# A change to a kernel

A Trainium2 kernel in raw Bass. Each change is traced through the code before it is run; then its result is given, and at the end why.

## The inputs

From the reference program:

~~~python
kernel_name = 'mk_xattn_ffn_d1_seqx_r2_861f9f'
~~~

The reference program's inputs, by name, type and shape:

~~~text
x: float32 [2, 2048, 512]
ctx_1024: float32 [2, 77, 512]
L0_xattn_Wq: float32 [512, 512]
L0_xattn_bq: float32 [512]
L0_xattn_Wk: float32 [512, 512]
L0_xattn_bk: float32 [512]
L0_xattn_Wv: float32 [512, 512]
L0_xattn_bv: float32 [512]
L0_xattn_Wo: float32 [512, 512]
L0_xattn_bo: float32 [512]
L0_ffn_w_gate: float32 [1408, 512]
L0_ffn_w_up: float32 [1408, 512]
L0_ffn_w_down: float32 [512, 1408]
~~~

## The kernel

This version passes the check below. Parts that the changes do not touch are left out, as marked.

~~~python
from collections import namedtuple
from contextlib import ExitStack
import numpy as np
import concourse.bass as bass
from concourse import mybir
F32 = mybir.dt.float32
F32R = mybir.dt.float32r
BF16 = mybir.dt.bfloat16
I16 = mybir.dt.int16
ACT = mybir.ActivationFunctionType
ALU = mybir.AluOpType
AX = mybir.AxisListType
P = 128
B, SEQ, E = 2, 2048, 512
CTX = 77
HEADS, HD = 16, 32
FF = 1408
EC = E // P
FC = FF // P
T = B * SEQ // P
# ... lines 21 to 36 left out
BLK = 16
# ... lines 38 to 42 left out
ULP_SHIFT = 2.0 ** 22
ULP_FLOOR = 1.5 * ULP_SHIFT
RING = 5
GU_N = 352
GU = FF // GU_N
HQ_GROUPS = [(0, 4), (4, 8), (8, FC)]
SC = FC + EC
SB = SC * P // BLK
def valid(t):
    return not isinstance(t, int) or 0 <= t < T
def reached(value):
    return not isinstance(value, int) or value > 0
# ... lines 55 to 60 left out
        self.cols = slice(lo, hi)
        self.blocks = slice(lo and lo // BLK, hi and hi // BLK)
ALL = Part()
class Quant:
    def __init__(self, ctx, nc, name, n):
        nb = n // BLK
        sb = lambda s, shape, dt=F32: ctx.enter_context(nc.sbuf_tensor(f"{name}_{s}", shape, dt))
        sem = lambda s: ctx.enter_context(nc.semaphore(f"{name}_{s}"))
        self.amax, self.scale = sb("amax", [P, nb]), sb("scale", [P, nb])
        self.inv, self.ninv = sb("inv", [P, nb]), sb("ninv", [P, nb])
        self.z, self.magic = sb("z", [P, n]), sb("magic", [P, n], BF16)
        self.amax_ready, self.scale_ready = sem("amax_ready"), sem("scale_ready")
        self.inv_ready, self.ninv_ready = sem("inv_ready"), sem("ninv_ready")
        self.z_ready, self.shifted_ready = sem("z_ready"), sem("shifted_ready")
        self.magic_ready, self.sum_ready, self.grid_ready = sem("magic_ready"), sem("sum_ready"), sem("grid_ready")
    def block_max(self, v, src, part=ALL):
        v.tensor_reduce(self.amax[:, part.blocks], blocks(src[:, part.cols]), AX.X, ALU.max,
                        apply_absolute_value=True).then_inc(self.amax_ready, 1)
    def block_scale(self, v, done, factor=1.0 / QMAX, part=ALL):
        v.wait_ge(self.amax_ready, done)
        v.tensor_scalar(self.scale[:, part.blocks], self.amax[:, part.blocks], factor, TINY,
                        ALU.mult, ALU.max).then_inc(self.scale_ready, 1)
    def invert(self, v, done, part=ALL):
        v.wait_ge(self.scale_ready, done)
        v.reciprocal(self.inv[:, part.blocks], self.scale[:, part.blocks]).then_inc(self.inv_ready, 1)
    def negate(self, v, done, factor=1.0, part=ALL):
        v.wait_ge(self.inv_ready, done)
        v.tensor_scalar(self.ninv[:, part.blocks], self.inv[:, part.blocks], factor, -TIES_DOWN,
                        ALU.mult, ALU.mult).then_inc(self.ninv_ready, 1)
    def divide(self, v, done, src, part=ALL):
        v.wait_ge(self.ninv_ready, done)
        v.tensor_tensor(blocks(self.z[:, part.cols]), blocks(src[:, part.cols]), bcast(self.ninv[:, part.blocks], BLK),
                        ALU.mult).then_inc(self.z_ready, 1)
    def shift(self, s, done, part=ALL):
        s.wait_ge(self.z_ready, done)
        s.activation(self.magic[:, part.cols], self.z[:, part.cols], ACT.Copy, scale=ULP_SHIFT).then_inc(self.shifted_ready, 1)
    def make_magic(self, v, done, part=ALL):
        v.wait_ge(self.shifted_ready, done)
        magic = self.magic[:, part.cols].bitcast(I16)
        v.tensor_scalar(magic, magic, EXP_MASK, HALF_BIT, ALU.bitwise_and, ALU.bitwise_or).then_inc(self.magic_ready, 1)
    def add_magic(self, v, done, part=ALL):
        v.wait_ge(self.magic_ready, done)
        v.scalar_tensor_tensor(out=self.z[:, part.cols], in0=self.magic[:, part.cols], scalar=ULP_FLOOR,
                               in1=self.z[:, part.cols], op0=ALU.max, op1=ALU.add).then_inc(self.sum_ready, 1)
    def take_magic(self, v, done, part=ALL):
        v.wait_ge(self.sum_ready, done)
        v.scalar_tensor_tensor(out=self.z[:, part.cols], in0=self.magic[:, part.cols], scalar=ULP_FLOOR,
                               in1=self.z[:, part.cols], op0=ALU.max, op1=ALU.subtract).then_inc(self.grid_ready, 1)
    def rescale(self, v, done, out, part=ALL):
        v.wait_ge(self.grid_ready, done)
# ... lines 111 to 123 left out
class Setup:
    def __init__(self, nc):
        with ExitStack() as sctx:
            def row(*tiles):
                sctx.enter_context(nc.sbuf_tensor(f"kept_{tiles[0][0]}", [P, KEPT], F32))
                made = [sctx.enter_context(nc.sbuf_tensor(name, shape, F32)) for name, shape in tiles]
                used = sum(int(np.prod(shape[1:])) for _, shape in tiles)
                sctx.enter_context(nc.sbuf_tensor(f"left_{tiles[0][0]}", [P, ROOM - used], F32))
# ... lines 132 to 136 left out
class Shared:
    def __init__(self, ctx, nc):
        sb = lambda name, shape, dt=F32: ctx.enter_context(nc.sbuf_tensor(name, shape, dt))
        self.setup = Setup(nc)
        self.wguh, self.wgul = sb("wguh", [P, EC, 2 * FF], F32R), sb("wgul", [P, EC, 2 * FF], F32R)
# ... lines 142 to 148 left out
        self.quant = Quant(ctx, nc, "quant", E)
        self.xn_ps = ctx.enter_context(nc.psum_tensor("xn_ps", [P, 512], F32))
        self.x1_stored, self.wd_stored = ctx.enter_context(nc.semaphore("x1_stored")), ctx.enter_context(nc.semaphore("wd_stored"))
GU_PIECES = 2 * FC
PIECES = GU_PIECES + FC
class FfnInput:
    def __init__(self, ctx, nc, k):
        sb = lambda name, shape: ctx.enter_context(nc.sbuf_tensor(name, shape, F32))
        sem = lambda name: ctx.enter_context(nc.semaphore(name))
        self.k, self.quant = k, k.quant
# ... lines 159 to 165 left out
        self.xqT_done, self.xqh_ready, self.xql_ready = sem("xqT_done"), sem("xqh_ready"), sem("xql_ready")
# ... lines 167 to 172 left out
    def norm_stats(self, dve, t):
        dve.wait_ge(self.x1_loaded, 16 * (t + 1))
        dve.bn_stats(self.stats[:], self.x1(t)).then_inc(self.stats_ready, 1)
        dve.wait_ge(self.stats_ready, 1)
        dve.wait_ge(self.stats_ready, t + 1)
        dve.bn_aggr(self.mv[:], self.stats[:]).then_inc(self.mv_ready, 1)
    def scalars(self, pool, t):
        pool.wait_ge(self.mv_ready, t + 1)
        pool.tensor_tensor(self.nmean[:], self.mv[:, 0:1], self.k.minus_one[:], ALU.mult).then_inc(self.nmean_ready, 1)
        pool.tensor_tensor(self.veps[:], self.mv[:, 1:2], self.k.eps[:], ALU.add).then_inc(self.veps_ready, 1)
        pool.wait_ge(self.veps_ready, t + 1)
        if reached(t):
            pool.wait_ge(self.quant.ninv_ready, PIECES + t)
        pool.tensor_tensor(self.rstd[:], self.veps[:], self.k.half_neg[:], ALU.pow).then_inc(self.rstd_ready, 1)
        pool.wait_ge(self.rstd_ready, t + 1)
        pool.tensor_tensor(self.rstd_q[:], self.rstd[:], self.k.over_qmax[:], ALU.mult).then_inc(self.rstd_q_ready, 1)
    def centre(self, act, t):
        act.wait_ge(self.nmean_ready, t + 1)
        act.wait_ge(self.x1_loaded, 16 * (t + 1))
        if reached(t):
            act.wait_ge(self.quant.z_ready, PIECES + t)
        act.activation(self.k.xn[:], self.x1(t), ACT.Identity, bias=self.nmean[:, 0:1], scale=1.0).then_inc(self.xc_ready, 1)
    def block_max(self, dve, t):
        dve.wait_ge(self.xc_ready, t + 1)
        self.quant.block_max(dve, self.k.xn[:])
    def invert(self, dve, t):
        dve.wait_ge(self.rstd_q_ready, t + 1)
        self.quant.block_scale(dve, PIECES + t + 1, factor=self.rstd_q[:, 0:1])
        self.quant.invert(dve, PIECES + t + 1)
# ... lines 202 to 207 stand in the diff
        self.quant.rescale(dve, PIECES + t + 1, self.k.w_q[:]).then_inc(self.xq_ready, 1)
    def transpose(self, pe, t):
        pe.wait_ge(self.xq_ready, t + 1)
        if reached(t):
            pe.wait_ge(self.xql_ready, t)
        for c in range(EC):
            last = pe.transpose(self.k.xn_ps[:, c * P:(c + 1) * P], self.k.w_q[:, c * P:(c + 1) * P], self.k.ident[:])
        last.then_inc(self.xqT_done, 1)
    def high(self, act, t):
        act.wait_ge(self.xqT_done, t + 1)
        act.activation(self.k.xnh[:].rearrange("p c k -> p (c k)"), self.k.xn_ps[:], ACT.Copy).then_inc(self.xqh_ready, 1)
    def low(self, dve, t):
        dve.wait_ge(self.xqh_ready, t + 1)
        dve.tensor_tensor(self.k.xnl[:].rearrange("p c k -> p (c k)"), self.k.xn_ps[:],
                          self.k.xnh[:].rearrange("p c k -> p (c k)").bitcast(F32), ALU.subtract).then_inc(self.xql_ready, 1)
Parts = namedtuple("Parts", "sp pool pe act dve")
Over = namedtuple("Over", "q_done q_taken probsT_taken att_ready wo_done x1_ready xb_ready")
def attention(nc, keep, k, f, x, ctx_in, Wq, bq, Wk, bk, Wv, bv, Wo, bo, w_gate, w_up, w_down, x1_dram, wd_dram):
    with ExitStack() as ctx:
        sb = lambda name, shape, dt=F32: ctx.enter_context(nc.sbuf_tensor(name, shape, dt))
        ps = lambda name, shape: ctx.enter_context(nc.psum_tensor(name, shape, F32))
        sem = lambda name: keep.enter_context(nc.semaphore(name))
# ... lines 230 to 240 left out
        xin, xn, xnh, xnl, w_q, wquant, xn_ps = k.xin, k.xn, k.xnh, k.xnl, k.w_q, k.quant, k.xn_ps
# ... lines 242 to 305 left out
        def first_input(a, *tiles):
            return isinstance(a, int) and a - T + 1 in (tiles or (0, 1))
        def sp_part(sp):
# ... lines 309 to 317 left out
            def load_piece(n):
                if n >= 2:
                    sp.wait_ge(wquant.z_ready, n - 1)
# ... lines 321 to 330 left out
            def store_piece(n):
# ... lines 332 to 336 left out
                sp.dma_start(wd_dram[:, :, c, :], wd_out[:, c % 2].bitcast(F32)).then_inc(wd_stored, 16)
# ... lines 338 to 350 left out
            sp.dma_start(bv_all[:], bv.rearrange("(a n) -> a n", a=1).to_broadcast(bv_all.shape)).then_inc(bv_loaded, 16)
            sp.dma_start(bo_all[:], bo.rearrange("(a n) -> a n", a=1).to_broadcast(bo_all.shape)).then_inc(rows_loaded, 16)
# ... lines 353 to 368 left out
            for t in range(T):
                if t + 4 < PIECES:
# ... lines 371 to 376 left out
                if GU_PIECES <= t + 3 < PIECES:
                    store_piece(t + 3)
        def pool_part(pool):
# ... lines 380 to 389 left out
            def divide_piece(n):
                wquant.divide(pool, n + 1, w_in[:, n % 2, :])
# ... lines 392 to 395 left out
            def iteration(a, n, down=None):
# ... lines 397 to 399 left out
                if valid(a + 2):
# ... lines 401 to 426 left out
            row_scale(2)
            divide_piece(2)
            add_bias(1)
# ... lines 430 to 436 stand in the diff
                return max(0, min(n - EC, EC)) + max(0, n - 3 * EC)
            def weight_transposed(i):
                for d in range(EC):
# ... lines 440 to 488 left out
            def transpose_piece(n):
                pe.wait_ge(wq_ready, n + 1)
                if isinstance(n, int):
# ... lines 492 to 496 left out
                for c in range(4):
                    last = pe.transpose(xn_ps[:, c * P:(c + 1) * P], w_q[:, c * P:(c + 1) * P], ident[:])
# ... lines 499 to 515 left out
            def transpose_xn(t):
                pe.wait_ge(xn_ready, t + 1)
                if not isinstance(t, int) or t >= 2:
                    pe.wait_ge(wl_ready, t + 1 if not isinstance(t, int) else min(t + 1, PIECES))
                elif t == 1:
                    pe.wait_ge(wl_ready, 1)
                for c in range(EC):
                    last = pe.transpose(xn_ps[:, c * P:(c + 1) * P], xn[:, c * P:(c + 1) * P], ident[:])
# ... lines 524 to 566 left out
            def iteration(a, n, down=None):
# ... lines 568 to 579 left out
                if isinstance(a, int) and a == T:
                    first_gate(pe, 0)
                if isinstance(a, int) and a == T + 1:
                    first_gate(pe, 1)
                if valid(a - 2):
                    project_out(a - 2)
                if valid(a):
                    scores(a)
                if valid(a - 1):
                    probs_v(a - 1)
                if isinstance(a, int) and a == T:
# ... lines 591 to 593 left out
                if first_input(a, 0):
                    pe.wait_ge(wl_ready, PIECES)
# ... lines 596 to 613 left out
        def act_part(act):
            def att_high(t):
# ... lines 616 to 618 left out
                act.activation(ath[:].rearrange("p c k -> p (c k)"), w_ps[:], ACT.Copy).then_inc(ath_ready, 1)
            def q_copy(t):
# ... lines 621 to 623 left out
                act.activation(q[:], q_ps[:], ACT.Copy).then_inc(q_copied, 1)
            def piece_high(n, down):
                act.wait_ge(wT_done, n + 1)
                if down:
                    c = n - GU_PIECES
                    if isinstance(c, int) and c >= 2:
                        act.wait_ge(wd_stored, 16 * (c - 1))
                    if not isinstance(c, int):
                        act.wait_ge(wd_stored, 16 * (c - 1))
                    dst = wd_out[:, c % 2, 0, :].rearrange("p (c k) -> p c k", k=P)
                else:
                    dst = k.wguh[:, :, bass.ds(n * P, P)]
                act.activation(dst, xn_ps[:].rearrange("p (c k) -> p c k", k=P), ACT.Copy).then_inc(wh_ready, 1)
            def probs_copy(t):
                if reached(t):
                    act.wait_ge(pv_done, 2 * t)
                for bank in range(S_BANKS):
                    n0, n1 = 4 * bank, min(4 * bank + 4, 2 * PV_CHUNKS)
                    act.wait_ge(pT_done, S_BANKS * t + bank + 1)
                    act.activation(probsT[:, n0:n1, :].rearrange("p c k -> p (c k)"), s_ps[:, bank, 0:(n1 - n0) * P],
                                   ACT.Copy).then_inc(pT_ready, 1)
            def xn_high(t):
# ... lines 646 to 648 left out
                act.activation(xnh[:].rearrange("p c k -> p (c k)"), xn_ps[:], ACT.Copy).then_inc(xnh_ready, 1)
            def exps(t):
                if reached(t):
                    act.wait_ge(pT_done, S_BANKS * t)
                for bank in range(S_BANKS):
                    act.wait_ge(nsmax_ready, S_BANKS * t + bank + 1)
                    heads = range(bank * S_HEADS, min((bank + 1) * S_HEADS, HEADS))
                    for h in heads:
                        o = (h % S_HEADS) * CTX
                        last = act.activation(probs[:, h * CTX:(h + 1) * CTX], s_ps[:, bank, o:o + CTX], ACT.Exp,
                                              bias=nsmax[:, h:h + 1], scale=SCALE)
                    last.then_inc(probs_ready, 1)
            def iteration(a, n, down=None):
                down = n >= GU_PIECES if isinstance(n, int) else down
                if first_input(a, 0):
                    act.wait_ge(xnT_done, T)
# ... lines 665 to 670 stand in the diff
                    att_high(a - 2)
                if valid(a - 1):
# ... lines 673 to 679 stand in the diff
                if valid(a):
                    exps(a)
                if piece(n):
                    piece_high(n, down)
                if first_input(a, 0):
                    act.wait_ge(q_done, T)
                    f.high(act, 0)
            def weight_high(i):
                for n in range(i * EC, (i + 1) * EC):
                    act.wait_ge(wt_done, n + 1)
                    act.activation((wkt, wqh, wvt, woh)[i][:, n % EC, :], tp[:, n % TP, :], ACT.Copy).then_inc(wth_ready, 1)
# ... lines 691 to 693 left out
            wquant.shift(act, 1)
# ... lines 695 to 697 left out
            wquant.shift(act, 2)
# ... lines 699 to 702 left out
            wquant.shift(act, 3)
            piece_high(2, False)
            run(act, iteration, 1)
        def dve_part(dve):
            def att_low(t):
# ... lines 708 to 710 left out
                dve.tensor_tensor(atl[:].rearrange("p c k -> p (c k)"), w_ps[:],
                                  ath[:].rearrange("p c k -> p (c k)").bitcast(F32), ALU.subtract).then_inc(atl_ready, 1)
# ... lines 713 to 717 left out
            def xn_low(t):
                dve.wait_ge(xnh_ready, t + 1)
                dve.tensor_tensor(xnl[:].rearrange("p c k -> p (c k)"), xn_ps[:],
                                  xnh[:].rearrange("p c k -> p (c k)").bitcast(F32), ALU.subtract).then_inc(xnl_ready, 1)
# ... lines 722 to 749 left out
            def norm_stats(t):
                dve.wait_ge(x_loaded, 16 * (t + 1))
                dve.bn_stats(stats[:], xin[:, t % RING, :]).then_inc(stats_ready, 1)
                dve.wait_ge(stats_ready, 1)
                dve.wait_ge(stats_ready, t + 1)
                dve.bn_aggr(mv[:], stats[:]).then_inc(mv_ready, 1)
            def norm_apply(t):
# ... lines 757 to 759 left out
                dve.tensor_scalar(xn[:], xin[:, t % RING, :], mv[:, 0:1], rstd[:, 0:1],
                                  ALU.subtract, ALU.mult).then_inc(xn_ready, 1)
            def piece_low(n, down):
                dve.wait_ge(wh_ready, n + 1)
                if down:
                    c = n - GU_PIECES
                    high, low = (wd_out[:, c % 2, i, :].rearrange("p (c k) -> p c k", k=P) for i in range(2))
                else:
                    high, low = (w[:, :, bass.ds(n * P, P)] for w in (k.wguh, k.wgul))
                dve.tensor_tensor(low, xn_ps[:].rearrange("p (c k) -> p c k", k=P), high.bitcast(F32),
                                  ALU.subtract).then_inc(wl_ready, 1)
            def iteration(a, n, down=None):
                down = n >= GU_PIECES if isinstance(n, int) else down
                w = w_in[:, n % 2, :]
                u = a - T + 1
# ... lines 775 to 785 stand in the diff
                    wquant.block_scale(dve, n + 1)
                    wquant.invert(dve, n + 1)
                    wquant.negate(dve, n + 1)
                if valid(a):
                    q_bias(a)
# ... lines 791 to 799 stand in the diff
                    wquant.take_magic(dve, n + 1)
                if first_input(a):
                    wquant.take_magic(dve, PIECES + u + 1)
                if valid(a - 2):
                    residual(a - 2)
                if first_input(a):
                    if u == 0:
                        dve.wait_ge(wT_done, PIECES)
                    f.rescale(dve, u)
                if valid(a):
# ... lines 810 to 816 stand in the diff
                if valid(a + 2):
                    norm_apply(a + 2)
                if piece(n):
                    piece_low(n, down)
                if first_input(a, 0):
                    f.low(dve, 0)
# ... lines 823 to 847 left out
            def weight_low(i):
                hi, lo = ((wqh, wql), (woh, wol))[i // 2]
                for n in range(i * EC, (i + 1) * EC):
                    dve.wait_ge(wth_ready, n + 1)
                    dve.tensor_tensor(lo[:, n % EC, :], tp[:, n % TP, :], hi[:, n % EC, :].bitcast(F32),
                                      ALU.subtract).then_inc(wtl_ready, 1)
            def piece_scales(n):
                dve.wait_ge(piece_loaded, 16 * (n + 1))
                wquant.block_max(dve, w_in[:, n % 2, :])
# ... lines 857 to 859 left out
                wquant.invert(dve, n + 1)
                wquant.negate(dve, n + 1)
            def piece_rounded(n):
                wquant.make_magic(dve, n + 1)
                wquant.add_magic(dve, n + 1)
# ... lines 865 to 867 left out
            norm_stats(0)
# ... lines 869 to 872 left out
            norm_stats(1)
# ... lines 874 to 884 left out
            norm_stats(2)
# ... lines 886 to 893 left out
        over = Over(q_done, q_ready, pT_ready, att_ready, wo_done, x1_ready, xb_ready)
        return Parts(sp_part, pool_part, pe_part, act_part, dve_part), over
def feed_forward(nc, keep, k, f, over, x1_dram, wd_dram, st_dram, out):
    with ExitStack() as ctx:
        sb = lambda name, shape, dt=F32: ctx.enter_context(nc.sbuf_tensor(name, shape, dt))
        sem = lambda name: keep.enter_context(nc.semaphore(name))
# ... lines 900 to 902 left out
        wd = sb("wd", [P, 2, FC, E], F32R)
        hqf = sb("hqf", [P, FC, P])
        hqh, hql = sb("hqh", [P, FC, P], F32R), sb("hql", [P, FC, P], F32R)
        y = sb("y", [P, 2, E])
        hquant = Quant(ctx, nc, "hquant", FF)
        hg = sb("hg", [P, FF], BF16)
        hgt = sb("hgt", [P, FC, P], BF16)
        xgt = sb("xgt", [P, EC, P], BF16)
        xf = k.w_q[:].rearrange("p (c k) -> p c k", k=P)
        scale_cols = sb("scale_cols", [P, SB])
        scale_rows = sb("scale_rows", [SB, P])
        scale_wide = sb("scale_wide", [P, SC, P])
# ... lines 915 to 919 left out
        wd_loaded = sem("wd_loaded")
        xqh, xql, xquant = k.xnh, k.xnl, k.quant
        gate_done, up_done, silu_ready, hid_ready = (sem(n) for n in ("gate_done", "up_done", "silu_ready", "hid_ready"))
# ... lines 923 to 928 stand in the diff
        down_done, y_ready, y_stored = sem("down_done"), sem("y_ready"), sem("y_stored")
        x1_t = x1_dram.rearrange("(t p) d -> t p d", p=P)
        out_t = out.rearrange("b (t p) d -> (b t) p d", p=P)
        NG = len(HQ_GROUPS)
        END = T - 1
        lasth, lastl = (w[:, 0, 0:FF].rearrange("p (c k) -> p c k", k=P) for w in (k.wguh, k.wgul))
        FIRST_PART, LAST_PART = Part(None, 2 * GU_N), Part(2 * GU_N, None)
        def looped(t):
# ... lines 937 to 942 stand in the diff
            return isinstance(t, int) and t == END - 1
        LOOP_FROM, LOOP_TO = 4, T - 2
        MID = HQ_GROUPS[1][1]
        penh, penl = (w[:, 1, 0:FF].rearrange("p (c k) -> p c k", k=P) for w in (k.wguh, k.wgul))
        def high_of(t):
            return lasth if is_end(t) else penh if is_pen(t) else hqh[:]
        def low_of(t):
            return lastl if is_end(t) else penl if is_pen(t) else hql[:]
# ... lines 951 to 959 left out
        def attention_over(eng):
            eng.wait_ge(over.wo_done, T)
            eng.wait_ge(over.x1_ready, T)
            eng.wait_ge(over.xb_ready, T)
            eng.wait_ge(k.wd_stored, 16 * FC)
            eng.wait_ge(k.x1_stored, 16 * T)
        def first_gate(pe, c):
            if c == 0:
                pe.wait_ge(f.xqh_ready, 1)
                pe.wait_ge(f.xql_ready, 1)
# ... lines 970 to 972 left out
            cols = slice(c * GU_N, (c + 1) * GU_N)
            split_matmuls(pe, g_ps[:, c, 0:GU_N], [
                (xqh[:, d, :], xql[:, d, :], k.wguh[:, d, cols], k.wgul[:, d, cols]) for d in range(EC)
            ]).then_inc(gate_done, 1)
        def first_up(pe):
            cols = slice(FF, FF + GU_N)
            split_matmuls(pe, u_ps[:, 0, 0:GU_N], [
                (xqh[:, d, :], xql[:, d, :], k.wguh[:, d, cols], k.wgul[:, d, cols]) for d in range(EC)
            ]).then_inc(up_done, 1)
        def sp_part(sp):
            def store(t):
                sp.wait_ge(y_ready, t + 1)
                if reached(t):
                    sp.wait_ge(y_stored, 16 * t)
                sp.dma_start(out_t[t], y[:, t % 2, :]).then_inc(y_stored, 16)
            def scales_out(t):
                sp.wait_ge(rows_ready, t + 1)
                sp.dma_start(st_dram.rearrange("b (c k) -> (b c) k", k=P), scale_rows[:]).then_inc(rows_stored, 16)
            def grid_transposed(t):
                sp.wait_ge(hquant.grid_ready, t + 1)
                if reached(t):
                    sp.wait_ge(hqf_ready, t)
                sp.dma_start_transpose(hgt[:], hg[:]).then_inc(hgt_loaded, 16)
# ... lines 996 to 1013 stand in the diff
                    if a - 3 + RING < T:
                        f.load(sp, a - 3 + RING, x1_t[a - 3 + RING])
                if looped(a - 1):
# ... lines 1017 to 1053 stand in the diff
                pe.wait_ge(last_ready, 1 if g == 0 else 2)
                if g < 2:
                    pe.wait_ge(rows_ready, END)
                else:
                    pe.wait_ge(lastl_ready, g - 1)
                c0, c1 = HQ_GROUPS[g]
                for c in range(c0, c1):
                    transposed = pe.transpose(hq_ps[:, g % 2, c - c0, :], hquant.z[:, c * P:(c + 1) * P], ident[:])
                transposed.then_inc(lastT_done, 1)
            def down(t, c0=0, c1=FC):
                if c0 == 0:
                    if is_pen(t) or is_end(t):
                        pe.wait_ge(hid_ready, GU * T)
# ... lines 1067 to 1073 stand in the diff
                        pe.wait_ge(hql_ready, t + 1)
                high, low, total = high_of(t), low_of(t), sum_of(t)
                for g, (first, end) in enumerate(HQ_GROUPS):
                    for c in range(max(first, c0), min(end, c1)):
                        if is_end(t) and c == first:
                            pe.wait_ge(lasth_ready, g + 1)
                            pe.wait_ge(lastl_ready, g + 1)
                        pe.matmul(total, high[:, c, :], wd[:, 0, c, :], start=(c == 0), stop=False)
                        pe.matmul(total, high[:, c, :], wd[:, 1, c, :], start=False, stop=False)
                        summed = pe.matmul(total, low[:, c, :], wd[:, 0, c, :], start=False, stop=(c == FC - 1))
                if c1 == FC:
                    summed.then_inc(down_done, 1)
            def iteration(a):
                if valid(a) and reached(a):
                    gate(a, 0)
                    up(a, 0)
                if looped(a - 1):
                    scales_transposed(a - 1)
                if valid(a):
# ... lines 1093 to 1104 stand in the diff
            run(pe, iteration)
            last_transposed(0)
            down(END - 1, 0, MID)
            last_transposed(1)
            last_transposed(2)
            down(END - 1, MID, FC)
            down(END)
        def act_part(act):
            def silu_of_gate(t, c):
                if not reached(GU * t + c):
                    act.wait_ge(over.q_done, T)
                act.wait_ge(gate_done, GU * t + c + 1)
                if reached(GU * t + c - 1):
                    act.wait_ge(hid_ready, GU * t + c - 1)
# ... lines 1119 to 1134 stand in the diff
                    act.wait_ge(rows_stored, 16 * t)
                act.activation(scale_rows[:], hq_ps[0:SB, 0, 0, :], ACT.Copy).then_inc(rows_ready, 1)
            def hq_high(t):
                act.wait_ge(hqf_ready, t + 1)
                if is_pen(t):
# ... lines 1140 to 1145 stand in the diff
                c0, c1 = HQ_GROUPS[g]
# ... lines 1147 to 1171 stand in the diff
                    hquant.shift(act, T, FIRST_PART)
                if valid(a):
# ... lines 1174 to 1182 stand in the diff
            hquant.shift(act, T + 1, LAST_PART)
            last_high(1)
            last_high(2)
        def dve_part(dve):
            def gate_times_up(t, c):
                if not reached(GU * t + c):
                    dve.wait_ge(over.q_done, T)
                dve.wait_ge(silu_ready, GU * t + c + 1)
                dve.wait_ge(up_done, GU * t + c + 1)
                dve.tensor_tensor(hid[:, c * GU_N:(c + 1) * GU_N], u_ps[:, c % 2, 0:GU_N], silu[:, c % 2, :],
                                  ALU.mult).then_inc(hid_ready, 1)
            def grid(t):
                dve.wait_ge(hquant.sum_ready, t + 1)
                if reached(t):
                    dve.wait_ge(hgt_loaded, 16 * t)
                dve.scalar_tensor_tensor(out=hg[:], in0=hquant.magic[:], scalar=ULP_FLOOR, in1=hquant.z[:],
                                         op0=ALU.max, op1=ALU.subtract).then_inc(hquant.grid_ready, 1)
            def hq_full(t):
                dve.wait_ge(hgt_loaded, 16 * (t + 1))
                dve.wait_ge(wide_loaded, 16 * (P // BLK) * (t + 1))
                dve.tensor_tensor(hqf[:], hgt[:], scale_wide[:, 0:FC, :], ALU.mult).then_inc(hqf_ready, 1)
            def hq_low(t):
                dve.wait_ge(hqh_ready, t + 1)
                dve.tensor_tensor(low_of(t), hqf[:], high_of(t).bitcast(F32), ALU.subtract).then_inc(hql_ready, 1)
            def last_low(g):
                dve.wait_ge(lasth_ready, g + 1)
                c0, c1 = HQ_GROUPS[g]
                dve.tensor_tensor(lastl[:, c0:c1, :], hq_ps[:, g % 2, 0:c1 - c0, :], lasth[:, c0:c1, :].bitcast(F32),
                                  ALU.subtract).then_inc(lastl_ready, 1)
            def divide_last(part, done):
                hquant.block_scale(dve, done, part=part)
                hquant.invert(dve, done, part=part)
                hquant.negate(dve, done, part=part)
                hquant.divide(dve, done, hid[:], part)
            def round_last(part, done):
                hquant.make_magic(dve, done, part)
                hquant.add_magic(dve, done, part)
                hquant.take_magic(dve, done, part)
                hquant.rescale(dve, done, hquant.z[:], part).then_inc(last_ready, 1)
            def add_residual(t):
                dve.wait_ge(down_done, t + 1)
# ... lines 1224 to 1242 stand in the diff
                    if reached(a - 1):
                        dve.wait_ge(cols_ready, a - 1)
                    hquant.block_scale(dve, done)
                    hquant.invert(dve, done)
                    hquant.negate(dve, done)
                    hquant.divide(dve, done, hid[:])
                if looped(a - 2):
# ... lines 1250 to 1282 stand in the diff
                    hquant.block_max(dve, hid[:], FIRST_PART)
                    divide_last(FIRST_PART, T)
                    round_last(FIRST_PART, T)
# ... lines 1286 to 1295 stand in the diff
            hquant.block_max(dve, hid[:], LAST_PART)
            hq_low(END - 1)
            divide_last(LAST_PART, T + 1)
# ... lines 1299 to 1306 left out
def program(nc, x, ctx_in, Wq, bq, Wk, bk, Wv, bv, Wo, bo, w_gate, w_up, w_down, out):
    x1_dram = nc.dram_tensor("x1_dram", (B * SEQ, E), F32, kind="Internal").ap()
    wd_dram = nc.dram_tensor("wd_dram", (P, 2, FC, E), F32, kind="Internal").ap()
    st_dram = nc.dram_tensor("st_dram", (P // BLK, SC * P), F32, kind="Internal").ap()
    with ExitStack() as ctx:
        k = Shared(ctx, nc)
        f = FfnInput(ctx, nc, k)
        att, over = attention(nc, ctx, k, f, x, ctx_in, Wq, bq, Wk, bk, Wv, bv, Wo, bo, w_gate, w_up, w_down, x1_dram,
                              wd_dram)
        ffn, first_gate, first_up = feed_forward(nc, ctx, k, f, over, x1_dram, wd_dram, st_dram, out)
# ... lines 1317 to 1353 left out
~~~

## The check

Each version is built for the chip and then run in the instruction-level simulator with its race detector on. The run must end, and the outputs must be finite and agree with the reference within bounds. A version can fail by a data race, a semaphore race, a deadlock, NaN or inf, wrong values, a read of memory that it has not written, or a refusal by the build. The simulator fills memory that was never written with NaN and refuses most reads of bytes that still belong to an earlier tile.

## Change 1, to the kernel above

~~~diff
--- before.py
+++ after.py
@@ -202,6 +202,10 @@
     def divide(self, dve, t):
         self.quant.negate(dve, PIECES + t + 1, factor=self.rstd[:, 0:1])
         self.quant.divide(dve, PIECES + t + 1, self.k.xn[:])
+    def grid(self, dve, t):
+        dve.wait_ge(self.quant.sum_ready, PIECES + t + 1)
+        dve.scalar_tensor_tensor(out=self.quant.magic[:], in0=self.quant.magic[:], scalar=ULP_FLOOR, in1=self.quant.z[:],
+                                 op0=ALU.max, op1=ALU.subtract).then_inc(self.quant.grid_ready, 1)
     def rescale(self, dve, t):
         if reached(t):
             dve.wait_ge(self.xqT_done, t)
@@ -430,7 +434,7 @@
             add_bias(2)
             rescale_piece(2)
             run(pool, iteration, 1)
-            for t in range(2):
+            for t in range(3):
                 f.scalars(pool, t)
         def pe_part(pe, first_gate, first_up):
             def lows_of(n):
@@ -665,6 +669,8 @@
                     f.centre(act, 0)
                 if first_input(a, 1):
                     f.centre(act, 1)
+                if first_input(a, 2):
+                    f.centre(act, 2)
                 if valid(a):
                     q_copy(a)
                 if valid(a - 2):
@@ -673,7 +679,7 @@
                     probs_copy(a - 1)
                 if piece(n):
                     wquant.shift(act, n + 1)
-                if first_input(a):
+                if first_input(a, 0, 1, 2):
                     wquant.shift(act, PIECES + a - T + 2)
                 if valid(a + 1):
                     xn_high(a + 1)
@@ -775,11 +781,11 @@
                 if piece(n):
                     dve.wait_ge(piece_loaded, 16 * (n + 1))
                     wquant.block_max(dve, w)
-                if first_input(a):
+                if first_input(a, 0, 1, 2):
                     f.block_max(dve, u)
                 if valid(a - 2):
                     att_low(a - 2)
-                if first_input(a):
+                if first_input(a, 0, 1, 2):
                     f.invert(dve, u)
                     f.divide(dve, u)
                 if piece(n):
@@ -791,9 +797,11 @@
                 if piece(n):
                     wquant.make_magic(dve, n + 1)
                     wquant.add_magic(dve, n + 1)
-                if first_input(a):
+                if first_input(a, 0, 1, 2):
                     wquant.make_magic(dve, PIECES + u + 1)
                     wquant.add_magic(dve, PIECES + u + 1)
+                if first_input(a, 2):
+                    f.grid(dve, u)
                 if valid(a + 1):
                     xn_low(a + 1)
                 if piece(n):
@@ -810,7 +818,7 @@
                     score_max(a)
                 if valid(a + 2):
                     norm_stats(a + 2)
-                elif a - T + 2 in (0, 1):
+                elif a - T + 2 in (0, 1, 2):
                     f.norm_stats(dve, a - T + 2)
                 if valid(a - 1):
                     normalise_att(a - 1)
@@ -923,6 +931,7 @@
         cols_ready, rows_done, rows_ready = sem("cols_ready"), sem("rows_done"), sem("rows_ready")
         rows_stored, wide_loaded, hgt_loaded = sem("rows_stored"), sem("wide_loaded"), sem("hgt_loaded")
         xgt_loaded, xf_ready = sem("xgt_loaded"), sem("xf_ready")
+        x_wide_loaded, first_cols_ready = sem("x_wide_loaded"), sem("first_cols_ready")
         hqf_ready, hqh_ready, hql_ready = sem("hqf_ready"), sem("hqh_ready"), sem("hql_ready")
         last_ready, lastT_done, lasth_ready, lastl_ready = (sem(n) for n in (
             "last_ready", "lastT_done", "lasth_ready", "lastl_ready"))
@@ -937,6 +946,14 @@
             return not isinstance(t, int) or 0 <= t < END
         def direct(t):
             return not isinstance(t, int) or 2 <= t < T
+        def rounded(a):
+            if not isinstance(a, int):
+                return a + 2
+            return {0: 3, 1: None}.get(a, a + 2 if a + 2 < T else None)
+        def halves_of(t):
+            if isinstance(t, int) and t == 1:
+                return hqh[:, 0:EC, :], hql[:, 0:EC, :]
+            return xqh, xql
         def is_end(t):
             return isinstance(t, int) and t == END
         def is_pen(t):
@@ -996,18 +1013,22 @@
             def scales_in(t):
                 sp.wait_ge(rows_stored, 16 * (t + 1))
                 if reached(t):
-                    sp.wait_ge(hqf_ready, t)
                     sp.wait_ge(xf_ready, t)
                 for b in range(P // BLK):
-                    sp.dma_start(scale_wide[b * BLK:(b + 1) * BLK, :, :].rearrange("p c k -> p (c k)"),
-                                 st_dram[b:b + 1, :].to_broadcast([BLK, SC * P])).then_inc(wide_loaded, 16)
+                    sp.dma_start(scale_wide[b * BLK:(b + 1) * BLK, FC:SC, :].rearrange("p c k -> p (c k)"),
+                                 st_dram[b:b + 1, FC * P:SC * P].to_broadcast([BLK, EC * P])).then_inc(x_wide_loaded, 16)
+                if reached(t):
+                    sp.wait_ge(hqf_ready, t)
+                for b in range(P // BLK):
+                    sp.dma_start(scale_wide[b * BLK:(b + 1) * BLK, 0:FC, :].rearrange("p c k -> p (c k)"),
+                                 st_dram[b:b + 1, 0:FC * P].to_broadcast([BLK, FC * P])).then_inc(wide_loaded, 16)
             def x_transposed(t):
                 sp.wait_ge(xquant.grid_ready, PIECES + t + 1)
                 if reached(t - 2):
                     sp.wait_ge(xf_ready, t - 2)
                 sp.dma_start_transpose(xgt[:], xquant.magic[:]).then_inc(xgt_loaded, 16)
             attention_over(sp)
-            sp.dma_start(wd[:].bitcast(F32), wd_dram).then_inc(wd_loaded, 16)
+            sp.dma_start(wd[:, 0].bitcast(F32), wd_dram[:, 0]).then_inc(wd_loaded, 16)
             for a in range(T + 3):
                 if valid(a - 3):
                     store(a - 3)
@@ -1017,37 +1038,42 @@
                     scales_out(a - 1)
                     scales_in(a - 1)
                     grid_transposed(a - 1)
+                if a == 1:
+                    sp.dma_start(wd[:, 1].bitcast(F32), wd_dram[:, 1]).then_inc(wd_loaded, 16)
                 if direct(a + 2):
                     x_transposed(a + 2)
             sp.wait_ge(y_stored, 16 * T)
         def pool_part(pool):
             def iteration(a):
-                if direct(a + 2):
-                    f.scalars(pool, a + 2)
+                if rounded(a) is not None:
+                    f.scalars(pool, rounded(a))
             run(pool, iteration)
         def pe_part(pe):
             def gate(t, c):
                 if c == 0:
                     pe.wait_ge(f.xqh_ready, t + 1)
                     pe.wait_ge(f.xql_ready, t + 1)
+                high, low = halves_of(t)
                 cols = slice(c * GU_N, (c + 1) * GU_N)
                 if reached(GU * t + c - 1):
                     pe.wait_ge(silu_ready, GU * t + c - 1)
                 split_matmuls(pe, g_ps[:, c % 2, 0:GU_N], [
-                    (xqh[:, d, :], xql[:, d, :], k.wguh[:, d, cols], k.wgul[:, d, cols]) for d in range(EC)
+                    (high[:, d, :], low[:, d, :], k.wguh[:, d, cols], k.wgul[:, d, cols]) for d in range(EC)
                 ]).then_inc(gate_done, 1)
             def up(t, c):
+                high, low = halves_of(t)
                 cols = slice(FF + c * GU_N, FF + (c + 1) * GU_N)
                 if reached(GU * t + c - 1):
                     pe.wait_ge(hid_ready, GU * t + c - 1)
                 split_matmuls(pe, u_ps[:, c % 2, 0:GU_N], [
-                    (xqh[:, d, :], xql[:, d, :], k.wguh[:, d, cols], k.wgul[:, d, cols]) for d in range(EC)
+                    (high[:, d, :], low[:, d, :], k.wguh[:, d, cols], k.wgul[:, d, cols]) for d in range(EC)
                 ]).then_inc(up_done, 1)
             def scales_transposed(t):
                 pe.wait_ge(cols_ready, t + 1)
                 if reached(t):
                     pe.wait_ge(rows_ready, t)
                 else:
+                    pe.wait_ge(first_cols_ready, 1)
                     pe.wait_ge(over.att_ready, 2 * T)
                 pe.transpose(hq_ps[0:SB, 0, 0, :], scale_cols[:], ident[:]).then_inc(rows_done, 1)
             def last_transposed(g):
@@ -1067,7 +1093,7 @@
                     elif reached(t):
                         pe.wait_ge(y_ready, t)
                     else:
-                        pe.wait_ge(wd_loaded, 16)
+                        pe.wait_ge(wd_loaded, 16 * 2)
                         pe.wait_ge(over.x1_ready, T)
                     if not is_end(t):
                         pe.wait_ge(hqh_ready, t + 1)
@@ -1093,12 +1119,11 @@
                     if reached(a):
                         gate(a, 1)
                     up(a, 1)
+                    if not reached(a):
+                        f.transpose(pe, 1)
                     gate(a, 2)
                     up(a, 2)
                     gate(a, 3)
-                if not reached(a):
-                    f.transpose(pe, 1)
-                if valid(a):
                     up(a, 3)
                 if valid(a - 2):
                     down(a - 2)
@@ -1119,16 +1144,20 @@
                 act.activation(silu[:, c % 2, :], g_ps[:, c % 2, 0:GU_N], ACT.Silu).then_inc(silu_ready, 1)
             def turn_scales(t):
                 act.wait_ge(hquant.scale_ready, t + 1)
-                if not reached(t):
-                    attention_over(act)
                 if reached(t):
                     act.wait_ge(rows_done, t)
                 turned = scale_cols[:].rearrange("p (b c) -> p b c", c=SC)
                 last = act.activation(turned[:, :, 0:FC], hquant.scale[:].rearrange("p (c b) -> p b c", c=FC), ACT.Copy)
-                if direct(t + 2):
+                if reached(t) and direct(t + 2):
                     act.wait_ge(xquant.scale_ready, PIECES + t + 3)
                     last = act.activation(turned[:, :, FC:SC], xquant.scale[:].rearrange("p (c b) -> p b c", c=EC), ACT.Copy)
                 last.then_inc(cols_ready, 1)
+            def turn_first_scales():
+                attention_over(act)
+                act.wait_ge(xquant.scale_ready, PIECES + 3)
+                turned = scale_cols[:].rearrange("p (b c) -> p b c", c=SC)
+                act.activation(turned[:, :, FC:SC], xquant.scale[:].rearrange("p (c b) -> p b c", c=EC),
+                               ACT.Copy).then_inc(first_cols_ready, 1)
             def scale_rows_out(t):
                 act.wait_ge(rows_done, t + 1)
                 if reached(t):
@@ -1140,6 +1169,8 @@
                     act.wait_ge(up_done, GU * T)
                 elif reached(t):
                     act.wait_ge(down_done, t)
+                else:
+                    act.wait_ge(up_done, GU * 2)
                 act.activation(high_of(t), hqf[:], ACT.Copy).then_inc(hqh_ready, 1)
             def last_high(g):
                 act.wait_ge(lastT_done, g + 1)
@@ -1147,25 +1178,36 @@
                 act.activation(lasth[:, c0:c1, :], hq_ps[:, g % 2, 0:c1 - c0, :], ACT.Copy).then_inc(lasth_ready, 1)
             def x_high(t):
                 act.wait_ge(xf_ready, t - 1)
-                act.wait_ge(up_done, GU * t)
+                act.wait_ge(up_done, GU if isinstance(t, int) and t == 2 else GU * t)
                 act.activation(xqh[:], xf, ACT.Copy).then_inc(f.xqh_ready, 1)
+            def first_high():
+                act.wait_ge(f.xqT_done, 2)
+                act.activation(halves_of(1)[0].rearrange("p c k -> p (c k)"), k.xn_ps[:], ACT.Copy).then_inc(f.xqh_ready, 1)
             def iteration(a):
+                first = isinstance(a, int) and a < 3
+                x = rounded(a)
+                if not reached(a):
+                    turn_first_scales()
                 if looped(a - 1):
                     turn_scales(a - 1)
-                    hquant.shift(act, a)
-                if looped(a - 2):
-                    hq_high(a - 2)
+                    if not first:
+                        hquant.shift(act, a)
                 if valid(a):
                     silu_of_gate(a, 0)
                 if looped(a - 1):
                     scale_rows_out(a - 1)
+                    if first:
+                        hquant.shift(act, a)
+                if looped(a - 2):
+                    hq_high(a - 2)
                 if valid(a):
                     silu_of_gate(a, 1)
-                if direct(a + 2):
-                    f.centre(act, a + 2)
-                    if reached(a):
-                        act.wait_ge(xgt_loaded, 16 * a)
-                    xquant.shift(act, PIECES + a + 3)
+                if not reached(a):
+                    first_high()
+                if x is not None:
+                    f.centre(act, x)
+                    act.wait_ge(xgt_loaded, 16 * (x - 2))
+                    xquant.shift(act, PIECES + x + 1)
                 if valid(a):
                     silu_of_gate(a, 2)
                 if is_end(a):
@@ -1174,9 +1216,6 @@
                     silu_of_gate(a, 3)
                 if direct(a + 1):
                     x_high(a + 1)
-                elif not reached(a):
-                    act.wait_ge(up_done, GU)
-                    f.high(act, 1)
             run(act, iteration)
             hq_high(END - 1)
             last_high(0)
@@ -1224,19 +1263,22 @@
                 if reached(t - 1):
                     dve.wait_ge(y_stored, 16 * (t - 1))
                 dve.tensor_tensor(y[:, t % 2, :], sum_of(t), f.x1(t), ALU.add).then_inc(y_ready, 1)
-            def x_grid(t):
-                dve.wait_ge(xquant.sum_ready, PIECES + t + 1)
-                dve.scalar_tensor_tensor(out=xquant.magic[:], in0=xquant.magic[:], scalar=ULP_FLOOR, in1=xquant.z[:],
-                                         op0=ALU.max, op1=ALU.subtract).then_inc(xquant.grid_ready, 1)
             def x_full(t):
                 dve.wait_ge(xgt_loaded, 16 * (t - 1))
-                dve.wait_ge(wide_loaded, 16 * (P // BLK) * (t - 1))
+                dve.wait_ge(x_wide_loaded, 16 * (P // BLK) * (t - 1))
                 dve.tensor_tensor(xf, xgt[:], scale_wide[:, FC:SC, :], ALU.mult).then_inc(xf_ready, 1)
             def x_low(t):
                 dve.wait_ge(f.xqh_ready, t + 1)
                 dve.tensor_tensor(xql[:], xf, xqh[:].bitcast(F32), ALU.subtract).then_inc(f.xql_ready, 1)
+            def first_low():
+                attention_over(dve)
+                dve.wait_ge(f.xqh_ready, 2)
+                dve.tensor_tensor(halves_of(1)[1].rearrange("p c k -> p (c k)"), k.xn_ps[:],
+                                  halves_of(1)[0].rearrange("p c k -> p (c k)").bitcast(F32),
+                                  ALU.subtract).then_inc(f.xql_ready, 1)
             def iteration(a):
-                h, x = looped(a - 1), direct(a + 2)
+                h, x = looped(a - 1), rounded(a)
+                second = isinstance(a, int) and a == 1
                 done = a
                 if h:
                     hquant.block_max(dve, hid[:])
@@ -1250,33 +1292,43 @@
                     hq_full(a - 2)
                 if valid(a - 3):
                     add_residual(a - 3)
+                if second:
+                    dve.wait_ge(hquant.z_ready, done)
+                    gate_times_up(a, 0)
                 if h:
                     hquant.make_magic(dve, done)
                     hquant.add_magic(dve, done)
+                if valid(a) and not second:
+                    gate_times_up(a, 0)
+                if h:
                     grid(a - 1)
-                if valid(a):
-                    gate_times_up(a, 0)
-                if x:
-                    f.norm_stats(dve, a + 2)
+                if x is not None:
+                    f.norm_stats(dve, x)
                 if valid(a):
                     gate_times_up(a, 1)
-                if x:
-                    f.block_max(dve, a + 2)
+                if not reached(a):
+                    first_low()
+                if x is not None:
+                    f.block_max(dve, x)
                     if reached(a):
                         dve.wait_ge(cols_ready, a)
-                    f.invert(dve, a + 2)
-                    f.divide(dve, a + 2)
+                    else:
+                        dve.wait_ge(first_cols_ready, 1)
+                    f.invert(dve, x)
+                    f.divide(dve, x)
                 if looped(a - 2):
                     hq_low(a - 2)
                 if valid(a):
                     gate_times_up(a, 2)
-                if x:
-                    xquant.make_magic(dve, PIECES + a + 3)
-                    xquant.add_magic(dve, PIECES + a + 3)
+                if x is not None:
+                    xquant.make_magic(dve, PIECES + x + 1)
+                    xquant.add_magic(dve, PIECES + x + 1)
                 if direct(a + 1):
                     x_full(a + 1)
-                if x:
-                    x_grid(a + 2)
+                if x is not None:
+                    f.grid(dve, x)
+                if second:
+                    x_low(a + 1)
                 if is_end(a):
                     dve.wait_ge(hid_ready, GU * a + 2)
                     dve.wait_ge(cols_ready, END)
@@ -1286,10 +1338,8 @@
                     hq_full(END - 1)
                 if valid(a):
                     gate_times_up(a, 3)
-                if direct(a + 1):
+                if direct(a + 1) and not second:
                     x_low(a + 1)
-                elif not reached(a):
-                    f.low(dve, 1)
                 if valid(a):
                     dve.wait_ge(hid_ready, GU * (a + 1))
             run(dve, iteration)
~~~

### Trace

1. Hunks in order.
- `FfnInput.grid` is new: it writes `quant.magic` and increments `grid_ready`.
- Attention prepares three FFN inputs: pool scalars, `centre(act, 2)`, the shift, block max, invert, divide, magic and `norm_stats` for tile 2.
- New semaphores `x_wide_loaded` and `first_cols_ready`. New helpers `rounded` (0→3, 1→None, a→a+2) and `halves_of` (tile 1 in `hqh/hql[:, 0:EC, :]`).
- `scales_in` becomes two sets of eight DMAs, on `x_wide_loaded` and `wide_loaded`.
- The `wd` load is split in two, and the wait becomes 32.
- PE runs `f.transpose(pe, 1)` earlier.
- ACT gains `turn_first_scales` and `first_high`, and moves `hq_high(a - 2)` and the first shifts behind `scale_rows_out`.
- DVE gains `first_low`, moves `x_low(2)` and `gate_times_up(1, 0)`, and has `x_full` wait on `x_wide_loaded`.

2. Does tile 2 fit the attention tail? With T = 32, `first_input(a, 2)` means a = 33, a trip that exists since `valid(a - 2)` must reach 31. `norm_stats(2)` comes at a = 32, behind `block_max(1)` and `invert(1)`, whose waits (`xc_ready` 2, `rstd_q_ready` 2) protect `nmean` and `mv`. `centre(2)` waits `z_ready` PIECES+2 before it overwrites `xn`. The load of `x1(2)` is in lines left out. The quant counts run in order 0, 1, 2, then 3 in FFN trip 0, because `rounded(0)` is 3 and `rounded(2)` is 4.

3. Is `magic` kept until its transpose has read it? For x = 3, ACT runs `act.wait_ge(xgt_loaded, 16 * (x - 2))`, which is 16, tile 2's transpose. For x = 4 it is 32. That holds. `xquant.scale` of tile 2 is read by `turn_first_scales`, and DVE waits `first_cols_ready` 1 before `invert(3)` overwrites it.

4. Are tile 1's halves safe in `hqh`/`hql`? `first_high` follows `attention_over(act)`, and `first_low` has its own. `hq_high(0)` waits `up_done, GU * 2` = 8, so all of tile 1's matmuls have ended; `hq_low(0)` follows `hqh_ready` 1. `x_high(2)` needs only `up_done` 4, since `xqh` then serves tile 0 alone. `x_low(2)` follows `xqh_ready` 3. `xqh_ready` counts 1, 2, 3 and so do the gates. `x_full(2)` overwrites `w_q` after `first_low`, which waited `xqh_ready` 2, behind `xqT_done` 2.

5. Deadlock in trips 0 to 2? Trip 0: ACT runs silu 0 and 1, `first_high` (PE `transpose(1)` stands before `gate(0, 2)`), `centre(3)`, and a shift needing `z_ready` PIECES+4, which DVE gives before `gate_times_up(0, 2)`. SP reaches `x_transposed(2)` at a = 0. Trip 1: DVE's `x_low(2)` stands before `gate_times_up(1, 3)` and needs `x_high(2)`, behind silu(1, 3). That silu needs `hid_ready` 6, given by `gate_times_up(1, 1)`, which comes earlier. Trip 2: ACT shifts before `hq_high(0)`, so `make_magic(2)` can proceed. No cycle appears.

6. `wd_loaded`: two DMAs, total 32, and the only shown wait is for 32. The second load is issued at SP a = 1, before `down(0)` in PE trip 2. The shapes agree.

7. `scales_in` and its DRAM source. The reads are of `st_dram[b:b+1, 0:FC * P]` on `wide_loaded` and of the last 512 columns on `x_wide_loaded`. The next writer is `scales_out(t)`: `sp.wait_ge(rows_ready, t + 1)`, then a DMA into all of `st_dram`. Question: what makes `scales_out(1)` wait until the eight wide reads of `scales_in(0)` have ended?

8. In the old code `x_full(2)`, in DVE trip 1, waited `wide_loaded` 128, meaning all reads of `scales_in(0)`. Everything DVE did in trip 2, including `scale_ready` 2, came after. ACT also ran `hq_high(0)`, behind `hqf_ready` 1, before `scale_rows_out(1)`. Both links are now changed: `x_full` waits `x_wide_loaded` only, and `hq_high(a - 2)` stands after `scale_rows_out(a - 1)`.

9. The chain behind `rows_ready` 2, backwards.
- `scale_rows_out(1)` waits `rows_done` 2 and `rows_stored` 16.
- PE's `scales_transposed(1)` waits `cols_ready` 2 and `rows_ready` 1, behind `gate(2, 0)` and `up(2, 0)`; these need `xqh_ready` 3, `xql_ready` 3, `silu_ready` 7 and `hid_ready` 7, all from trip 1 work.
- `turn_scales(1)` waits `hquant.scale_ready` 2, `rows_done` 1 and `xquant.scale_ready` PIECES+4.
- DVE gives `scale_ready` 2 in trip 2 by `hquant.block_scale(dve, done)`, which precedes `hq_full(a - 2)`. The first wait for `wide_loaded` 128 is in that `hq_full(0)`, so it is later.
- DVE trip 1 waits `x_wide_loaded` 128 and `xgt_loaded` 16, neither covering the wide reads.

10. Does SP close it? Between the two stand `grid_transposed(0)`, the `wd[:, 1]` load and `x_transposed(3)`; their waits are `hquant.grid_ready` 1, `xquant.grid_ready` and `xf_ready` 1. None is for `wide_loaded`. `store` is not reached at a = 2. The Trainium skill's DMA page says that nothing orders DMAs across the 16 engines and that the completion semaphore is the ordering an author has. Being on the SP queue therefore does not close it; the code itself waits `rows_stored` between two SP DMAs.

11. Middle trip, t = 10: `scales_out(10)` at a = 11 also passes `store(8)`, whose `y_ready` 9 leads to `hqf_ready` 9, that is `scales_in(8)`. The reads of `scales_in(9)` are covered as well, since DVE runs `hq_full(9)`, which waits `wide_loaded` 1280, before `add_residual(8)`. The last trips have the same shape: `store(28)` stands before `scales_out(30)`.

12. Is `scale_wide` itself protected? The x half is rewritten after `xf_ready` t, the wide half after `hqf_ready` t. These close, so the fault is confined to `st_dram`.

13. Weighing: no deadlock, illegal operand or unwritten read was found in the printed lines. `scales_out(1)` overwrites `st_dram[:, 0:FC * P]` with no wait on the wide reads of `scales_in(0)`. The values may still come out right, because the reads usually finish first, but the race detector should see an unordered write after read in DRAM. The remaining doubt is whether it treats DMAs of one queue as ordered. The forecast is a data race.

Verdict before the run: it fails with a data race (chance of passing: 32 in 100).

### Result

The version failed with a data race.

~~~text
RaceCondition: Single-core race (core 0)
WRITE(st_dram) without proper synchronization with prior op READ(st_dram) that updates wide_loaded to 16, but this WRITE only waited on wide_loaded >= 0. Both are SDMA packets (numbered per (queue, engine) ring, over the whole run, in the order their producers registered them): prior is packets on HWDGE queue of SP (qSPDynamicHW) engines 0,1,2,3,4,5,6,7,8,9,10,11,12,13,14,15 (#158 on engine 0); current is packets on HWDGE queue of SP (qSPDynamicHW) engines 0,1,2,3,4,5,6,7,8,9,10,11,12,13,14 (#169 on engine 0): the two DMAs spray these bytes over their engines differently (or the simulator does [cut]
Prior Instruction I-415 :  SP DMACopy out=[dt.float32@scale_wide_set:[[1920, 16], [1, 1408]]] in=[dt.float32@st_dram_set:[[0, 16], [1, 1408]]] queue=qSPDynamicHW mode=Copy oob_is_err=True cce_op=AluOpType.bypass single_packet=False ant_dge_precooked=True  update:S[wide_loaded]+=16
Current Instruction I-430 :  SP DMACopy wait:S[rows_ready]>=2 out=[dt.float32@st_dram_set:[[128, 120], [1, 128]]] in=[dt.float32@scale_rows_set:[[128, 120], [1, 128]]] queue=qSPDynamicHW mode=Copy oob_is_err=True cce_op=AluOpType.bypass single_packet=False ant_dge_precooked=True  update:S[rows_stored]+=16
~~~

## Trying a fix

Steps 7 to 10 found this fault. I-415 is the last wide read of a `scales_in` (partition 1920 / 16 = 120, 1408 columns, `wide_loaded`). I-430 waits `rows_ready` 2, so it is `scales_out(1)`, which requires no `wide_loaded`. A repair must make `scales_out(t)` wait for all 8 * t wide reads. The message is cut after "the simulator does".

~~~diff
--- before.py
+++ after.py
@@ -1005,4 +1005,6 @@
             def scales_out(t):
                 sp.wait_ge(rows_ready, t + 1)
+                if reached(t):
+                    sp.wait_ge(wide_loaded, 16 * (P // BLK) * t)
                 sp.dma_start(st_dram.rearrange("b (c k) -> (b c) k", k=P), scale_rows[:]).then_inc(rows_stored, 16)
             def grid_transposed(t):
~~~

`scales_out(1)` now waits `wide_loaded` 128, the total of `scales_in(0)`; each later t adds 128. SP has issued those reads one trip earlier, so the wait needs nothing behind itself and adds no cycle. The next increments follow it on SP. The x reads are already covered: `x_full(t + 1)` waits for them before DVE gives `scale_ready` t + 1. The remaining risk is a second fault hidden by this one, perhaps in left-out lines. Chance of passing: 83 in 100.

The patched version passed the check.

The run confirms the wait on `wide_loaded` in `scales_out`; the patched version was not run on a chip. It cures the fault and keeps the whole change. It gives up, for `scales_out(1)`, the overlap of the `st_dram` rewrite, and of the SP work behind it, with the wide reads. The text before the diff calls I-415 "the last wide read" at partition 120. But 1920 is the row step, 15 × 128, and "updates wide_loaded to 16" marks the first read, b = 0.

## Why change 1 failed

Nothing orders DMA packets across engines, as the Trainium skill's DMA page says, so a write to `st_dram` that is spread over the engines differently from earlier reads needs a completion wait that covers them.

Before the change, two links carried `wide_loaded` 128 into the chain behind `scales_out(1)`. `x_full(2)` waited for it in DVE trip 1, and ACT ran `hq_high(0)`, behind `hqf_ready` 1, before `scale_rows_out(1)`.

On a chip a late read could fetch tile 1's scales for tile 0, since nothing holds the write back; not run.

The trace in hindsight. The deciding steps 7 to 10 hold: step 7 asked the question, step 8 named both links lost, and steps 9 and 10 showed that neither the `rows_ready` 2 chain nor SP's own waits reach `wide_loaded` 128. The message settles step 13's doubt for this pair: one queue gives order only within one ring, and these bytes are spread differently, over 16 engines against 15. Step 13's "the reads usually finish first" is a guess about timing. Step 2 left the load of `x1(2)` to lines left out; the patched version passed with that load unchanged.

To carry over. When a change splits one DMA's completion count in two or moves a consumer later, list every write that the old wait also held back, including rewrites of the DRAM source, and find for each a wait on the new count, its own or one that it is ordered behind; issue from the same queue does not replace it where the packets may be spread over different engines.
